# A change to a kernel

A Trainium2 kernel in raw Bass for eight cores. Each change is traced through the code before it is run; then its result is given, and at the end why.

## The inputs

The reference program's inputs, by name, type and shape, before any split over the cores:

~~~text
x: float32 [1, 2048, 256]
ctx_768: float32 [1, 1601, 192]
g_xattn: float32 [1]
g_ffn: float32 [1]
L0_xattn_Wq: float32 [256, 256]
L0_xattn_bq: float32 [256]
L0_xattn_Wk: float32 [192, 256]
L0_xattn_bk: float32 [256]
L0_xattn_Wv: float32 [192, 256]
L0_xattn_bv: float32 [256]
L0_xattn_Wo: float32 [256, 256]
L0_xattn_bo: float32 [256]
L0_ffn_router_W: float32 [2, 256, 6]
L0_ffn_router_b: float32 [2, 6]
L0_ffn_gate_bias: float32 [2, 6]
L0_ffn_exp_Wup: float32 [6, 256, 256]
L0_ffn_exp_bup: float32 [6, 256]
L0_ffn_exp_Wg: float32 [6, 256, 256]
L0_ffn_exp_bg: float32 [6, 256]
L0_ffn_exp_Wdown: float32 [6, 256, 256]
L0_ffn_exp_bdown: float32 [6, 256]
L0_ffn_share_Wup: float32 [256, 512]
L0_ffn_share_bup: float32 [512]
L0_ffn_share_Wg: float32 [256, 256]
L0_ffn_share_bg: float32 [256]
L0_ffn_share_Wdown: float32 [256, 256]
L0_ffn_share_bdown: float32 [256]
L0_ffn_norm_w: float32 [2, 256]
~~~

## The kernel

This version passes the check below. Parts that the changes do not touch are left out, as marked.

~~~python
from contextlib import ExitStack
import numpy as np
import concourse.bass as bass
from concourse import mybir
F32 = mybir.dt.float32
F32R = mybir.dt.float32r
ALU = mybir.AluOpType
ACT = mybir.ActivationFunctionType
AX = mybir.AxisListType
CORES = 8
P = 128
D = 256
C = D // P
NTOK = 2048
TOK = NTOK // CORES
TILES = TOK // P
DC = 192
DR = DC - P
KEYS = 1601
KPAD = KEYS + 1
KB = (KEYS + P - 1) // P
YN_HALF = (range(0, 7), range(7, KB))
SW = KEYS // 4
SB = [(0, SW), (SW, 2 * SW), (2 * SW, 3 * SW), (3 * SW, KPAD)]
TGRP = [range(0, 2), range(2, 6), range(6, 9), range(9, KB)]
NE = 6
ROUNDS = 2
UNITS = 2 + NE
SHARED = (1, 2)
DOWNS = UNITS - 1
DCOUNT = DOWNS - 1 + TILES
SCALE = 1.0 / float(np.sqrt(D // 8))
LN_EPS = 1e-5
RMS_EPS = 1e-6
A, B, E, A_LO = 0, 1, 2, 3
Y, YB, Y_LO, YE = 0, 1, 2, 3
PASSES = ((A, Y), (A_LO, Y), (A, Y_LO), (B, YB), (E, YE))
ONE_HI, ONE_LO = 64, 96
HI, LO = 0, 1
SUM_COL = DC
KW = 2 * P + DR
WQ = 0
WK = WQ + C * D
WV = WK + C * KW
WO = WV + C * D
WA = WO + C * D
WARM = 2 * P
ATT_PARTS = (slice(WQ, WV), slice(WV, WO), slice(WO, WA))
MAT = C * D
WMATS = [3, 4] + [3] * (NE - 1)
WSETS = len(WMATS)
LATE_SETS = (5, 6)
SPLIT_ORDER = [(0, 0), (1, 0), (0, 1), (1, 1), (1, 2), (2, 0), (3, 0), (2, 1), (0, 2), (4, 0), (3, 1), (1, 3),
               (5, 0), (4, 1), (2, 2), (6, 0), (5, 1), (3, 2), (6, 1), (4, 2), (5, 2), (6, 2)]
BEFORE_NORM = 5
BQ = 0
BU = BQ + C
BG = BU + C * UNITS
NCOL = BG + C * UNITS
R_RB = 0
R_GB = R_RB + NE * ROUNDS
R_G = R_GB + NE * ROUNDS
NROW = R_G + 2
W_HI, W_LO, W_HI2 = 0, 32, 64
TWO_HI, TWO_LO = 31, 96
LN_BANKS, Q_BANKS, Z_BANKS, VO_BANK = (0, 3), (1, 2), (0, 3, 1), 6
SCORE = ((4, 5, 6, 7), (0, 1, 2, 3))
SCORE_ORDER = [(0, 0), (1, 0), (0, 1), (1, 1), (0, 2), (0, 3), (1, 2), (1, 3)]
U_BANK, UT_BANK, OUT_BANK = (4, 7), 5, (6, 4)
H_BANKS, G_BANKS, D_BANKS, R_BANK = (0, 1, 2), (3, 4), (5, 6), 7
XS_BANKS = (D_BANKS[0], G_BANKS[1])
WARM_START, WARM_GAP, WARM_NORM = 22, 3, 16
def weight_set(k):
    return k if k < SHARED[1] else k - 1
def up_mat(k):
    return 1 if k == SHARED[1] else 0
def gate_mat(k):
    return 2 if k in SHARED else 1
def down_mat(k):
    return 3 if k in SHARED else 2
def down_index(r, k):
    return DOWNS * r + (0 if k == 0 else k - 1)
def expert(k):
    return 0 if k == 0 else k - len(SHARED)
def late_unit(k):
    return 0 if k == 3 else k - 2
def wait(eng, sem, value):
    if value > 0:
        eng.wait_ge(sem, value)
def build(nc, x, ctxT, ctx, w_att, b_o, w_ffn, cols, rows, w_router, b_down, norm_rows, out):
    with ExitStack() as stack:
        place = [(nc.sbuf_base + 31) // 32 * 32]
        def at(name, shape, dt, offset):
            return nc.alloc_sbuf_tensor_at(name, shape, dt, offset=offset)
        def sb(name, shape, dt=F32):
            size = 4 * int(np.prod(shape[1:]))
            t = at(name, shape, dt, place[0])
            place[0] += (size + 31) // 32 * 32
            return t
        def sem(name):
            return stack.enter_context(nc.semaphore(name))
        colp = sb("colp", [P, NCOL])
# ... lines 103 to 131 left out
        rt_eq = sb("rt_eq", [P, TILES, NE, NE])
        rt_s = sb("rt_s", [P, TILES])
        rt_w = sb("rt_w", [P, TILES, NE])
        rt_n = sb("rt_n", [P, TILES, NE])
        rt_wf = sb("rt_wf", [P, TILES, NE])
        x_in = sb("x_in", [P, TILES, D])
        u_low = at("u_low", [P, TILES, D], F32, place[0])
        x2 = sb("x2", [P, TILES, D])
        state = sb("state", [P, TILES, D])
        wa = sb("wa", [P, WA])
        bo_rows = sb("bo_rows", [P, C * D])
        wvo_hi = sb("wvo_hi", [P, C, D], F32R)
        wvo_lo = sb("wvo_lo", [P, C, D], F32R)
        yn_raw = at("yn_raw", [P, KB, 2, DC], F32, place[0])
        yn = sb("yn", [P, KB, 2, DC], F32R)
        u32 = at("u32", [P, TILES, D], F32, place[0])
        ln_xn = sb("ln_xn", [P, TILES, D])
        xn_t = sb("xn_t", [P, C, TOK])
        q32 = sb("q32", [P, C, TOK])
        zt = sb("zt", [P, 4, TOK], F32R)
        uT_hi = sb("uT_hi", [P, TILES, C, P], F32R)
        uT_lo = sb("uT_lo", [P, TILES, C, P], F32R)
        xT_hi = sb("xT_hi", [P, C, TOK], F32R)
        xT_lo = sb("xT_lo", [P, C, TOK], F32R)
        w_hi, w_lo, w_raw = {}, {}, {}
        def place_set(s):
            w_hi[s] = sb(f"w_hi{s}", [P, WMATS[s] * MAT], F32R)
            w_raw[s] = at(f"w_raw{s}", [P, WMATS[s] * MAT], F32, place[0])
            w_lo[s] = sb(f"w_lo{s}", [P, WMATS[s] * MAT], F32R)
        for s in range(WSETS):
            if s not in LATE_SETS:
                place_set(s)
        shared = place[0]
        yk = sb("yk", [P, 4, KPAD], F32R)
        end = place[0]
        place[0] = shared
        for s in LATE_SETS:
# ... lines 169 to 189 left out
        ps = stack.enter_context(nc.psum_tensor("ps", [P, 8, 512], F32))
        def router_part(first, square=False):
            n = TILES * NE * (NE if square else 1)
            part = ps[:, R_BANK, TOK + first:TOK + first + n]
            if square:
                return part.rearrange("p (t a b) -> p t a b", t=TILES, a=NE)
            return part.rearrange("p (t a) -> p t a", t=TILES)
        g_ps, b_ps = (router_part(TILES * NE * i) for i in range(2))
        gt_ps, eq_ps = (router_part(TILES * NE * (2 + NE * i), True) for i in range(2))
        c_ps = router_part(TILES * NE * (2 + 2 * NE))
        ld_cols, ld_rows, ld_norm, ld_bo, ld_small = (sem(n) for n in (
            "ld_cols", "ld_rows", "ld_norm", "ld_bo", "ld_small"))
        ld_x = sem("ld_x")
        ld_wa = [sem(f"ld_wa{n}") for n in range(len(ATT_PARTS))]
        ld_y = [sem(f"ld_y{b}") for b in range(len(SB))]
        ld_yn = [sem(f"ld_yn{h}") for h in range(2)]
        ld_w = [[sem(f"ld_w{s}_{m}") for m in range(WMATS[s])] for s in range(WSETS)]
        out_done = sem("out_done")
        zeroed, ident_done, warm_done, pads_done, tri_done, half_done, one_rows, twos, small_hi, small_lo = (sem(n) for n in (
            "zeroed", "ident_done", "warm_done", "pads_done", "tri_done", "half_done", "one_rows", "twos", "small_hi", "small_lo"))
        y_lo, ye_lo, yn_split_hi, yn_split_lo = (sem(n) for n in ("y_lo", "ye_lo", "yn_split_hi", "yn_split_lo"))
        y_hi = [sem(f"y_hi{b}") for b in range(len(SB))]
        w_split_hi = [sem(f"w_split_hi{s}") for s in range(WSETS)]
        w_split_lo = [sem(f"w_split_lo{s}") for s in range(WSETS)]
        tanh_done = sem("tanh_done")
        ln_st, ln_ag, ln_var, ln_rs, ln_done, lnT_mm, lnT_act, lnT_dve = (sem(n) for n in (
            "ln_st", "ln_ag", "ln_var", "ln_rs", "ln_done", "lnT_mm", "lnT_act", "lnT_dve"))
        q_mm, q_act, q_dve, z_mm, z_act, z_dve = (sem(n) for n in ("q_mm", "q_act", "q_dve", "z_mm", "z_act", "z_dve"))
        wvo_mm, wvo_sum, wvo_act, wvo_dve = (sem(n) for n in ("wvo_mm", "wvo_sum", "wvo_act", "wvo_dve"))
        s_mm, s_max, s_max4, s_neg, s_exp = (sem(n) for n in ("s_mm", "s_max", "s_max4", "s_neg", "s_exp"))
        t_mm, t_act, t_dve = (sem(n) for n in ("t_mm", "t_act", "t_dve"))
        sum_done, inv_done, gate_done, u_part, u_mm, u_dve, uT_mm, uT_act, uT_dve, o_mm, o_x2, x2_kept = (sem(n) for n in (
            "sum_done", "inv_done", "gate_done", "u_part", "u_mm", "u_dve", "uT_mm", "uT_act", "uT_dve", "o_mm", "o_x2", "x2_kept"))
        xT_mm, xs_act, xs_dve = (sem(n) for n in ("xT_mm", "xs_act", "xs_dve"))
        h_mm, h_act, h_dve, g_mm, g_act, a_mul, a_sum, a_act, a_dve, a_pool, d_mm = (sem(n) for n in (
            "h_mm", "h_act", "h_dve", "g_mm", "g_act", "a_mul", "a_sum", "a_act", "a_dve", "a_pool", "d_mm"))
        y_dve = [sem(f"y_dve{t}") for t in range(TILES)]
        r_mm, r_chain, r_tanh, r_sig, r_ready, wT_mm, wT_act = (sem(n) for n in (
            "r_mm", "r_chain", "r_tanh", "r_sig", "r_ready", "wT_mm", "wT_act"))
        eps_done, sq_act, ms_pool, y_norm, e_w, f_dve = (sem(n) for n in (
            "eps_done", "sq_act", "ms_pool", "y_norm", "e_w", "f_dve"))
        def f(ap):
            return ap.bitcast(F32)
        def mat(m):
            return slice(m * MAT, m * MAT + MAT)
        def raw_block(b):
            lo, hi = SB[b]
            return y_raw[:, 2 * lo:2 * hi].rearrange("p (h n) -> p h n", h=2)
        def yn_half(v, h):
            return v[:, YN_HALF[h][0]:YN_HALF[h][-1] + 1, :]
        def attended(t):
            return ps[:, OUT_BANK[t], TOK:TOK + D]
        def turned(t):
            return ps[:, XS_BANKS[t], 0:D].rearrange("p (c n) -> p c n", c=C)
        def activations(r, k):
            if k == UNITS - 1:
                return aa
            bank = G_BANKS[(UNITS * r + k) % 2]
            return ps[:, bank, 0:C * TOK].rearrange("p (c n) -> p c n", c=C)
        def down_place(r, k, t):
            if k == UNITS - 1:
                return (H_BANKS[(UNITS * r + k - 1) % 3], G_BANKS[0])[t], 0
            return D_BANKS[down_index(r, k) % 2], t * D
        block = stack.enter_context(nc.Block())
        @block.sync
        def _(sp):
            sp.dma_start(x_in[:], x.rearrange("(p t) d -> p t d", t=TILES)).then_inc(ld_x, 16)
            def attention_weights(n):
                sp.dma_start(wa[:, ATT_PARTS[n]], w_att[:, ATT_PARTS[n]]).then_inc(ld_wa[n], 16)
            def context_block(b):
                lo, hi = SB[b]
                sp.dma_start(y_raw[:, 2 * lo:2 * hi], ctxT[:, 2 * lo:2 * hi]).then_inc(ld_y[b], 16)
            attention_weights(0)
            sp.dma_start(colp[:], cols).then_inc(ld_cols, 16)
            context_block(0)
            context_block(1)
# ... lines 266 to 274 left out
            def weights(s, m):
                first = (sum(WMATS[:s]) + m) * MAT
                sp.dma_start(w_raw[s][:, mat(m)], w_ffn[:, first:first + MAT]).then_inc(ld_w[s][m], 16)
            for s, m in SPLIT_ORDER[:2]:
                weights(s, m)
# ... lines 280 to 295 left out
        def _(pool):
# ... lines 297 to 305 left out
            pool.wait_ge(pads_done, TILES)
            nc.gpsimd.memset(f(yk[DR:P, YE, :]), 1.0).then_inc(one_rows, 1)
            pool.wait_ge(one_rows, 1)
            pool.wait_ge(half_done, 1)
            def ln_root(n, t):
                pool.wait_ge(ln_var, TILES * n + t + 1)
                nc.gpsimd.tensor_tensor(rstd[:, n, t:t + 1], var[:, n, t:t + 1], half[:], ALU.pow).then_inc(ln_rs, 1)
# ... lines 313 to 325 left out
            for column in (TWO_HI, TWO_LO):
                nc.gpsimd.memset(wp[:, :, column:column + 1], 2.0).then_inc(twos, 1)
            pool.wait_ge(ye_lo, len(SB))
            for h in range(2):
                pool.wait_ge(yn_split_hi, h + 1)
                nc.gpsimd.tensor_tensor(yn_half(yn[:, :, LO, :], h), yn_half(yn_raw[:, :, LO, :], h), f(yn_half(yn[:, :, HI, :], h)),
                                        ALU.subtract).then_inc(yn_split_lo, 1)
            pool.wait_ge(ld_small, 96)
            by_half = wr[:].rearrange("p u c h e -> p h (u c) e")
# ... lines 335 to 338 left out
            nc.gpsimd.tensor_tensor(by_half[:, 1], raw, f(wr[:]).rearrange("p u c h e -> p h (u c) e")[:, 0],
                                    ALU.subtract).then_inc(small_lo, 1)
            pool.wait_ge(small_lo, 1)
            nc.gpsimd.tensor_copy(bd[0:W_HI2, :], f(bd_hi[0:W_HI2, :])).then_inc(small_lo, 1)
            pool.wait_ge(small_lo, 2)
            nc.gpsimd.tensor_tensor(bd[W_HI2:P, :], bd_raw[W_HI2:P, :], f(bd_hi[W_HI2:P, :]), ALU.subtract).then_inc(small_lo, 1)
            pool.wait_ge(small_lo, 3)
            def set_low(s, m):
                pool.wait_ge(w_split_hi[s], m + 1)
                nc.gpsimd.tensor_tensor(w_lo[s][:, mat(m)], w_raw[s][:, mat(m)], f(w_hi[s][:, mat(m)]),
                                        ALU.subtract).then_inc(w_split_lo[s], 1)
            for s, m in SPLIT_ORDER[:BEFORE_NORM]:
                set_low(s, m)
# ... lines 352 to 357 left out
            def norm_root(r, t):
                pool.wait_ge(sq_act, TILES * r + t + 1)
                nc.gpsimd.tensor_tensor(root[:, t:t + 1], sums[:, t:t + 1], half[:], ALU.pow).then_inc(ms_pool, 1)
            for r in range(ROUNDS):
                m = down_index(r, UNITS - 1)
                pool.wait_ge(a_act, C * m + 1)
                nc.gpsimd.tensor_tensor(a_lo[:, m % 3, 0], aa[:, 0], f(a_hi[:, m % 3, 0]), ALU.subtract).then_inc(a_pool, 1)
                for t in range(TILES):
                    if r:
                        pool.wait_ge(y_norm, t + 1)
                    norm_root(r, t)
        @block.scalar
        def _(act):
            def context_high(b):
                lo, hi = SB[b]
                act.wait_ge(ld_y[b], 16)
                nc.scalar.copy(yk[:, Y:YB + 1, lo:hi], raw_block(b)).then_inc(y_hi[b], 1)
            def rows_high(h):
                act.wait_ge(ld_yn[h], 16)
                nc.scalar.copy(yn_half(yn[:, :, HI, :], h), yn_half(yn_raw[:, :, LO, :], h)).then_inc(yn_split_hi, 1)
            def set_high(s, m):
                act.wait_ge(ld_w[s][m], 16)
                nc.scalar.copy(w_hi[s][:, mat(m)], w_raw[s][:, mat(m)]).then_inc(w_split_hi[s], 1)
            act.wait_ge(lnT_mm, 1)
            nc.scalar.copy(xn_t[:, 0, :], ps[:, LN_BANKS[0], 0:TOK]).then_inc(lnT_act, 1)
            act.wait_ge(ld_cols, 16)
            act.wait_ge(q_mm, 1)
            nc.scalar.activation(q32[:, 0, :], ps[:, Q_BANKS[0], 0:TOK], ACT.Identity, bias=colp[:, BQ:BQ + 1]).then_inc(q_act, 1)
            def keys_high(part):
                act.wait_ge(z_mm, part + 1)
                nc.scalar.copy(zt[:, part, :], ps[:, Z_BANKS[part], 0:TOK]).then_inc(z_act, 1)
            keys_high(A)
            keys_high(B)
            keys_high(E)
            context_high(2)
            context_high(3)
            rows_high(0)
            def exponent(t):
                act.wait_ge(s_neg, t + 1)
                first = SCORE[t][0]
                nc.scalar.activation(prob[t][:, 0:3 * SW].rearrange("p (b n) -> p b n", b=3), ps[:, first:first + 3, 0:SW],
                                     ACT.Exp, bias=negm[:, t:t + 1], scale=SCALE,
                                     accum_out=rsum[:, t:t + 1]).then_inc(s_exp, 1)
                nc.scalar.activation(prob[t][:, 3 * SW:KEYS], ps[:, first + 3, 0:KEYS - 3 * SW], ACT.Exp,
                                     bias=negm[:, t:t + 1], scale=SCALE,
                                     accum_out=rsum2[:, t:t + 1]).then_inc(s_exp, 1)
            def probs_high(t, i):
                n, k0 = len(TGRP[i]) * P, TGRP[i][0] * P
                act.wait_ge(t_mm, 4 * t + i + 1)
                nc.scalar.copy(pT_hi[t][:, k0:k0 + n], ps[:, SCORE[t][i], 0:n]).then_inc(t_act, 1)
            def values_high(t):
                act.wait_ge(uT_mm, t + 1)
                nc.scalar.copy(uT_hi[:, t], ps[:, UT_BANK, t * D:t * D + D].rearrange("p (c n) -> p c n", c=C)).then_inc(uT_act, 1)
            def sets_high(first, end):
                for s, m in SPLIT_ORDER[first:end]:
                    set_high(s, m)
# ... lines 414 to 417 left out
            exponent(1)
            act.wait_ge(ld_rows, 16)
            nc.scalar.activation(tanh_g[:], rowp[:, R_G:R_G + 2], ACT.Tanh).then_inc(tanh_done, 1)
            sets_high(0, 1)
# ... lines 422 to 425 left out
            probs_high(1, 3)
            act.wait_ge(wvo_sum, 1)
            nc.scalar.copy(wvo_hi[:], ps[:, VO_BANK, :].rearrange("p (c n) -> p c n", c=C)).then_inc(wvo_act, 1)
            sets_high(1, 3)
            act.wait_ge(half_done, 1)
            nc.scalar.activation(warm[:], half[:], ACT.Silu)
            sets_high(3, 5)
            values_high(1)
            sets_high(5, 11)
            def input_high(r, t):
                act.wait_ge(xT_mm, TILES * r + t + 1)
                nc.scalar.copy(xT_hi[:, :, t * P:t * P + P], turned(t)).then_inc(xs_act, 1)
            def keep_attended(t):
                act.wait_ge(xs_dve, TILES)
                nc.scalar.copy(x2[:, t, :], attended(t)).then_inc(x2_kept, 1)
            def after_up(r, k):
                n = UNITS * r + k
                wait(act, g_mm, n - 1)
                act.wait_ge(h_mm, n + 1)
                for c in range(C):
                    nc.scalar.activation(h_hi[:, n % 2, c, :], ps[:, H_BANKS[n % 3], c * TOK:c * TOK + TOK], ACT.Identity,
                                         bias=colp[:, BU + C * k + c:BU + C * k + c + 1]).then_inc(h_act, 1)
            def after_gate(r, k):
                n = UNITS * r + k
                wait(act, a_mul, C * (n - 1))
                act.wait_ge(g_mm, n + 1)
                for c in range(C):
                    nc.scalar.activation(sg[:, n % 2, c, :], ps[:, G_BANKS[n % 2], c * TOK:c * TOK + TOK], ACT.Silu,
                                         bias=colp[:, BG + C * k + c:BG + C * k + c + 1]).then_inc(g_act, 1)
            def activated_high(r, k):
                n, m = UNITS * r + k, down_index(r, k)
                if m >= 3:
                    round_, unit = divmod(m - 3, DOWNS)
                    act.wait_ge(d_mm, DCOUNT * round_ + unit + 1 + (TILES - 1 if unit == DOWNS - 1 else 0))
                if k == UNITS - 1:
                    for c in range(C):
                        act.wait_ge(a_mul, C * n + c + 1)
                        nc.scalar.copy(a_hi[:, m % 3, c], aa[:, c]).then_inc(a_act, 1)
                else:
                    if k == SHARED[1]:
                        act.wait_ge(a_sum, r + 1)
                    else:
                        act.wait_ge(a_mul, C * n + C)
                    nc.scalar.copy(a_hi[:, m % 3], activations(r, k)).then_inc(a_act, C)
            def squares(r, t):
                act.wait_ge(eps_done, 1)
                act.wait_ge(y_dve[t], DOWNS * (r + 1))
                nc.scalar.activation(sq[:, t, :], acc[:, t, :], ACT.Square, scale=1.0 / float(np.sqrt(D)), accum_out=sums[:, t:t + 1]).then_inc(sq_act, 1)
            LATER = [14, 15, 17, 18, 19, 20, 21, 22, 22]
            for r in range(ROUNDS):
# ... lines 476 to 484 left out
                for k in range(UNITS):
                    if k == 4:
                        act.wait_ge(wT_mm, r + 1)
                        nc.scalar.copy(wT[:], ps[:, R_BANK, 0:TOK]).then_inc(wT_act, 1)
                    if k < UNITS - 1:
                        after_up(r, k + 1)
# ... lines 491 to 493 left out
                    if k == 1:
                        act.wait_ge(r_sig, r + 1)
                        nc.scalar.activation(rt_w[:], rt_w[:], ACT.Tanh, scale=0.5).then_inc(r_tanh, 1)
                    if k == 3:
# ... lines 498 to 505 left out
        def _(dve):
            nc.vector.memset(f(warm_rows[:]), 1.0).then_inc(warm_done, 1)
            for t in range(TILES):
                if t == 0:
                    dve.wait_ge(ld_x, 16)
                nc.vector.bn_stats(bn6[:, 0, t, :], x_in[:, t, :]).then_inc(ln_st, 1)
                dve.wait_ge(ln_st, t + 1)
                nc.vector.bn_aggr(mv[:, 0, t, :], bn6[:, 0, t, :]).then_inc(ln_ag, 1)
                dve.wait_ge(ln_ag, t + 1)
                nc.vector.tensor_scalar(var[:, 0, t:t + 1], mv[:, 0, t, 1:2], LN_EPS, None, ALU.add).then_inc(ln_var, 1)
            def context_low_a(b):
                lo, hi = SB[b]
                dve.wait_ge(y_hi[b], 1)
                nc.vector.tensor_tensor(yk[:, Y_LO, lo:hi], raw_block(b)[:, 0], f(yk[:, Y, lo:hi]), ALU.subtract).then_inc(y_lo, 1)
            def context_low_b(b):
                lo, hi = SB[b]
                nc.vector.tensor_tensor(yk[0:DR, YE, lo:hi], raw_block(b)[0:DR, 1], f(yk[0:DR, YB, lo:hi]),
                                        ALU.subtract).then_inc(ye_lo, 1)
            for t in range(TILES):
                dve.wait_ge(ln_rs, t + 1)
                nc.vector.tensor_scalar(ln_xn[:, t, :], x_in[:, t, :], mv[:, 0, t, 0:1], rstd[:, 0, t:t + 1],
                                        ALU.subtract, ALU.mult).then_inc(ln_done, 1)
            dve.wait_ge(lnT_mm, C)
            nc.vector.tensor_copy(xn_t[:, 1, :], ps[:, LN_BANKS[1], 0:TOK]).then_inc(lnT_dve, 1)
            dve.wait_ge(ld_cols, 16)
            dve.wait_ge(q_mm, C)
            nc.vector.tensor_scalar(q32[:, 1, :], ps[:, Q_BANKS[1], 0:TOK], colp[:, BQ + 1:BQ + 2], None, ALU.add).then_inc(q_dve, 1)
            def keys_low(part, rows_, column):
                dve.wait_ge(z_act, part + 1)
                nc.vector.tensor_tensor(zt[rows_, column, :], ps[rows_, Z_BANKS[part], 0:TOK], f(zt[rows_, part, :]),
                                        ALU.subtract).then_inc(z_dve, 1)
            context_low_a(0)
            dve.wait_ge(one_rows, 1)
            context_low_b(0)
            keys_low(A, slice(0, P), A_LO)
            keys_low(B, slice(DR, P), B)
            keys_low(E, slice(ONE_LO, ONE_LO + 1), E)
            for b in (1, 2, 3):
                context_low_a(b)
                context_low_b(b)
            def bank_max(t, b):
                lo, hi = SB[b]
                dve.wait_ge(s_mm, SCORE_ORDER.index((t, b)) + 1)
                nc.vector.tensor_reduce(bmax[:, t, b:b + 1], ps[:, SCORE[t][b], 0:min(hi, KEYS) - lo], AX.X,
                                        ALU.max).then_inc(s_max, 1)
            def neg_max(t):
                dve.wait_ge(s_max, len(SB) * (t + 1))
                nc.vector.tensor_reduce(rmax[:, t:t + 1], bmax[:, t, :], AX.X, ALU.max).then_inc(s_max4, 1)
                dve.wait_ge(s_max4, t + 1)
                nc.vector.tensor_scalar(negm[:, t:t + 1], rmax[:, t:t + 1], -SCALE, None, ALU.mult).then_inc(s_neg, 1)
            def probs_low(t, i):
                n, k0 = len(TGRP[i]) * P, TGRP[i][0] * P
                dve.wait_ge(t_act, 4 * t + i + 1)
                nc.vector.tensor_tensor(pT_lo[t][:, k0:k0 + n], ps[:, SCORE[t][i], 0:n], f(pT_hi[t][:, k0:k0 + n]),
                                        ALU.subtract).then_inc(t_dve, 1)
            def weight_sum(t):
                return u32[:, t, SUM_COL:SUM_COL + 1]
            def total(t):
                one = slice(t, t + 1)
                dve.wait_ge(s_exp, 2 * t + 2)
                if t == 0:
                    dve.wait_ge(zeroed, 6)
                nc.vector.tensor_scalar(weight_sum(t), rsum[:, one], rsum2[:, one], None, ALU.add).then_inc(sum_done, 1)
            def inverse(t):
                one = slice(t, t + 1)
                dve.wait_ge(sum_done, t + 1)
                nc.vector.reciprocal(rinv[:, one], weight_sum(t)).then_inc(inv_done, 1)
                dve.wait_ge(inv_done, t + 1)
                if t == 0:
                    dve.wait_ge(tanh_done, 1)
                nc.vector.tensor_scalar(scale_out[:, one], rinv[:, one], tanh_g[:, 0:1], None, ALU.mult).then_inc(gate_done, 1)
            def values(t):
                dve.wait_ge(u_mm, t + 1)
                nc.vector.tensor_copy(u_low[:, t, 0:DC], ps[:, U_BANK[t], DC:2 * DC]).then_inc(u_part, 1)
                dve.wait_ge(u_part, t + 1)
                nc.vector.tensor_tensor(u32[:, t, 0:DC], ps[:, U_BANK[t], 0:DC], u_low[:, t, 0:DC], ALU.add).then_inc(u_dve, 1)
            def values_low(t):
                dve.wait_ge(uT_act, t + 1)
                nc.vector.tensor_tensor(uT_lo[:, t], ps[:, UT_BANK, t * D:t * D + D].rearrange("p (c n) -> p c n", c=C),
                                        f(uT_hi[:, t]), ALU.subtract).then_inc(uT_dve, 1)
            def residual(t):
                dve.wait_ge(o_mm, t + 1)
                dve.wait_ge(gate_done, t + 1)
                nc.vector.scalar_tensor_tensor(out=attended(t), in0=attended(t), scalar=scale_out[:, t:t + 1],
                                               in1=x_in[:, t, :], op0=ALU.mult, op1=ALU.add).then_inc(o_x2, 1)
                dve.wait_ge(o_x2, t + 1)
                nc.vector.bn_stats(bn6[:, 1, t, :], attended(t)).then_inc(ln_st, 1)
            def variance(t):
                dve.wait_ge(ln_st, TILES + t + 1)
                nc.vector.bn_aggr(mv[:, 1, t, :], bn6[:, 1, t, :]).then_inc(ln_ag, 1)
                dve.wait_ge(ln_ag, TILES + t + 1)
                nc.vector.tensor_scalar(var[:, 1, t:t + 1], mv[:, 1, t, 1:2], LN_EPS, None, ALU.add).then_inc(ln_var, 1)
            def normed(t):
                dve.wait_ge(ln_rs, TILES + t + 1)
                nc.vector.tensor_scalar(state[:, t, :], attended(t), mv[:, 1, t, 0:1], rstd[:, 1, t:t + 1],
                                        ALU.subtract, ALU.mult).then_inc(ln_done, 1)
            for t in range(TILES):
                for b in range(len(SB)):
# ... lines 604 to 615 left out
            dve.wait_ge(ld_bo, 16)
            nc.vector.tensor_tensor(ps[:, VO_BANK, :], ps[:, VO_BANK, :], bo_rows[:], ALU.add).then_inc(wvo_sum, 1)
            probs_low(1, 2)
            probs_low(1, 3)
            inverse(0)
            dve.wait_ge(wvo_act, 1)
            nc.vector.tensor_tensor(wvo_lo[:], ps[:, VO_BANK, :].rearrange("p (c n) -> p c n", c=C), f(wvo_hi[:]),
                                    ALU.subtract).then_inc(wvo_dve, 1)
            total(1)
            inverse(1)
# ... lines 626 to 633 left out
            def input_low(r, t):
                dve.wait_ge(xs_act, TILES * r + t + 1)
                nc.vector.tensor_tensor(xT_lo[:, :, t * P:t * P + P], turned(t), f(xT_hi[:, :, t * P:t * P + P]),
                                        ALU.subtract).then_inc(xs_dve, 1)
            def h_low(r, k):
                n = UNITS * r + k
                dve.wait_ge(h_act, C * n + C)
                for c in range(C):
                    nc.vector.scalar_tensor_tensor(out=h_lo[:, n % 2, c, :], in0=ps[:, H_BANKS[n % 3], c * TOK:c * TOK + TOK],
                                                   scalar=colp[:, BU + C * k + c:BU + C * k + c + 1],
                                                   in1=f(h_hi[:, n % 2, c, :]), op0=ALU.add, op1=ALU.subtract).then_inc(h_dve, 1)
            def activated(r, k):
                n, m = UNITS * r + k, down_index(r, k)
                if k == UNITS - 1:
                    wait(dve, a_pool, r)
                for c in range(C):
                    dve.wait_ge(g_act, C * n + (c + 1 if k in (SHARED[0], UNITS - 1) else C))
                    dst = as0[:, c, :] if k == SHARED[0] else activations(r, k)[:, c, :]
                    nc.vector.scalar_tensor_tensor(out=dst, in0=ps[:, H_BANKS[n % 3], c * TOK:c * TOK + TOK],
                                                   scalar=colp[:, BU + C * k + c:BU + C * k + c + 1],
                                                   in1=sg[:, n % 2, c, :], op0=ALU.add, op1=ALU.mult).then_inc(a_mul, 1)
            def shared_sum(r):
                dve.wait_ge(a_mul, C * (UNITS * r + SHARED[1]) + C)
                nc.vector.tensor_tensor(activations(r, SHARED[1]), activations(r, SHARED[1]), as0[:], ALU.add).then_inc(a_sum, 1)
            def activated_low(r, k):
                m = down_index(r, k)
                chunks = slice(1, C) if k == UNITS - 1 else slice(0, C)
                dve.wait_ge(a_act, C * m + C)
                nc.vector.tensor_tensor(a_lo[:, m % 3, chunks], activations(r, k)[:, chunks], f(a_hi[:, m % 3, chunks]),
                                        ALU.subtract).then_inc(a_dve, C)
            CHAIN = 13
            def link(instruction, r, step):
                instruction.then_inc(r_chain, 1)
                dve.wait_ge(r_chain, CHAIN * r + step)
            def selected(r):
                def per_tile(first):
                    return rowp[:, first + r * NE:first + r * NE + NE].unsqueeze(1).broadcast_to([P, TILES, NE])
# ... lines 671 to 676 left out
                link(nc.vector.tensor_tensor(g_ps, gates[:, :, NE:2 * NE], rt_g[:], ALU.add), r, 2)
                nc.vector.tensor_tensor(b_ps, g_ps, per_tile(R_GB), ALU.add).then_inc(r_chain, 1)
                link(nc.vector.tensor_tensor(rt_b[:], g_ps, per_tile(R_GB), ALU.add), r, 4)
                mine = b_ps.unsqueeze(3).broadcast_to([P, TILES, NE, NE])
# ... lines 681 to 684 left out
            def gate_difference(r):
                link(nc.vector.tensor_tensor(rt_eq[:], gt_ps, rt_eq[:], ALU.add), r, 8)
                link(nc.vector.tensor_reduce(rt_n[:], rt_eq[:], AX.X, ALU.add), r, 9)
                link(nc.vector.scalar_tensor_tensor(out=rt_w[:], in0=rt_n[:], scalar=2.0, in1=g_ps,
                                                    op0=ALU.is_lt, op1=ALU.mult), r, 10)
                link(nc.vector.tensor_reduce(rt_s[:], rt_w[:], AX.X, ALU.add), r, 11)
                nc.vector.scalar_tensor_tensor(out=rt_w[:], in0=g_ps, scalar=2.0,
                                               in1=rt_s[:].unsqueeze(2).broadcast_to([P, TILES, NE]),
                                               op0=ALU.mult, op1=ALU.subtract).then_inc(r_sig, 1)
                nc.vector.tensor_scalar(c_ps, rt_n[:], 2.0, 0.5, ALU.is_lt, ALU.mult).then_inc(r_chain, 1)
            def route(r):
# ... lines 696 to 699 left out
                nc.vector.scalar_tensor_tensor(out=rt_wf[:], in0=rt_w[:], scalar=1.0, in1=c_ps,
                                               op0=ALU.add, op1=ALU.mult).then_inc(r_chain, 1)
                dve.wait_ge(r_chain, CHAIN * r + CHAIN)
                if r == 0:
# ... lines 704 to 706 left out
                dve.wait_ge(r_ready, 2 * r + 1)
                nc.vector.tensor_tensor(wp[:, :, W_LO:W_LO + NE], rt_wf[:], wp[:, :, W_HI:W_HI + NE], ALU.subtract).then_inc(r_ready, 1)
            def accumulate(r, k, tiles=range(TILES)):
                m = down_index(r, k)
                if k == 0:
                    dve.wait_ge(ln_done if r == 0 else y_norm, 2 * TILES if r == 0 else TILES * r)
                    dve.wait_ge(r_chain, CHAIN * r + CHAIN)
                for t in tiles:
# ... lines 715 to 723 left out
                    if k == SHARED[1]:
                        nc.vector.tensor_tensor(acc[:, t, 0:D], part, acc[:, t, 0:D], ALU.add).then_inc(y_dve[t], 1)
                    else:
                        nc.vector.scalar_tensor_tensor(out=acc[:, t, 0:D], in0=part, scalar=rt_wf[:, t, expert(k):expert(k) + 1],
                                                       in1=before[:, t, 0:D], op0=ALU.mult, op1=ALU.add).then_inc(y_dve[t], 1)
            for r in range(ROUNDS):
                for t in range(TILES):
# ... lines 731 to 768 left out
            for t in range(TILES):
                dve.wait_ge(ms_pool, TILES * last + t + 1)
                dve.wait_ge(e_w, t + 1)
                nc.vector.scalar_tensor_tensor(out=x2[:, t, :], in0=state[:, t, :], scalar=root[:, t:t + 1], in1=x2[:, t, :],
                                               op0=ALU.mult, op1=ALU.add).then_inc(f_dve, 1)
        @block.tensor
        def _(pe):
            def passes(dst, pairs, start=False, stop=False):
                for i, (left, right) in enumerate(pairs):
                    last = nc.tensor.matmul(dst, left, right, start=(start and i == 0), stop=(stop and i == len(pairs) - 1))
                return last
            def with_moving_high(terms):
                return [pair for wh, wl, vh, vl in terms for pair in ((wh, vh), (wl, vh))]
            def with_moving_low(terms):
                return [(wh, vl) for wh, wl, vh, vl in terms]
            def with_stationary_high(terms):
                return [pair for wh, wl, vh, vl in terms for pair in ((wh, vh), (wh, vl))]
            def with_stationary_low(terms):
                return [(wl, vh) for wh, wl, vh, vl in terms]
            def keep_warm(n, bank):
                for _ in range(n):
                    nc.tensor.matmul(ps[:, bank, 0:WARM], warm_rows[:, 0:P], warm_rows[:], start=True, stop=True)
            pe.wait_ge(warm_done, 1)
            keep_warm(WARM_START, SCORE[0][3])
            pe.wait_ge(ident_done, 1)
            pe.wait_ge(ln_done, TILES)
            for t in range(TILES):
                for c in range(C):
                    m = nc.tensor.transpose(ps[:, LN_BANKS[c], t * P:t * P + P], ln_xn[:, t, c * P:c * P + P], ident[:])
                    if t == TILES - 1:
                        m.then_inc(lnT_mm, 1)
            keep_warm(WARM_GAP, SCORE[0][3])
            pe.wait_ge(ld_wa[0], 16)
            for e in range(C):
                for c in range(C):
                    if e == 0:
                        pe.wait_ge(lnT_act if c == 0 else lnT_dve, 1)
                    start = WQ + c * D + e * P
                    m = nc.tensor.matmul(ps[:, Q_BANKS[e], 0:TOK], wa[:, start:start + P], xn_t[:, c, :],
                                         start=(c == 0), stop=(c == C - 1))
                m.then_inc(q_mm, 1)
            keep_warm(WARM_GAP, SCORE[0][3])
            for part in (A, B, E):
                for c in range(C):
                    pe.wait_ge(q_act if c == 0 else q_dve, 1)
                    start = WK + c * KW + {A: 0, B: P, E: P + DR}[part]
                    m = nc.tensor.matmul(ps[:, Z_BANKS[part], 0:TOK], wa[:, start:start + P], q32[:, c, :],
                                         start=(c == 0), stop=(c == C - 1))
                m.then_inc(z_mm, 1)
            def value_weights():
                pe.wait_ge(ld_wa[1], 16)
                pe.wait_ge(ld_wa[2], 16)
                pe.wait_ge(t_dve, 4)
                for j in range(C):
                    for c in range(C):
                        start = WV + c * D + j * P
                        m = nc.tensor.matmul(ps[:, VO_BANK, j * D:j * D + D], wa[:, start:start + P], wa[:, WO + c * D:WO + c * D + D],
                                             start=(c == 0), stop=(c == C - 1))
                m.then_inc(wvo_mm, 1)
            def scores(t, b, which):
                lo, hi = SB[b]
                for n in which:
                    left, right = PASSES[n]
                    if t == 0:
                        if b == 0 and n == 0:
                            pe.wait_ge(z_act, 1)
                        if b == 0 and left in (A_LO, B, E):
                            pe.wait_ge(z_dve, {A_LO: 1, B: 2, E: 3}[left])
                        if n == 0:
                            pe.wait_ge(y_hi[b], 1)
# ... lines 839 to 855 left out
            def prob_transposes(t):
                pe.wait_ge(pads_done, TILES)
                for i, group in enumerate(TGRP):
                    pe.wait_ge(s_exp, 2 * t + (1 if (group[-1] + 1) * P <= 3 * SW else 2))
                    for n, kb in enumerate(group):
                        m = nc.tensor.transpose(ps[:, SCORE[t][i], n * P:n * P + P], prob[t][:, kb * P:kb * P + P], ident[:])
                    m.then_inc(t_mm, 1)
# ... lines 863 to 879 left out
            def value_transposes(t):
                pe.wait_ge(u_dve, t + 1)
                if t == 0:
                    pe.wait_ge(t_dve, 2)
                for c in range(C):
                    m = nc.tensor.transpose(ps[:, UT_BANK, t * D + c * P:t * D + c * P + P], u32[:, t, c * P:c * P + P], ident[:])
                m.then_inc(uT_mm, 1)
            def attention_out(t):
                pe.wait_ge(uT_act, t + 1)
                if t == 0:
                    pe.wait_ge(wvo_dve, 1)
                    pe.wait_ge(t_dve, 3)
                terms = [(uT_hi[:, t, c, :], uT_lo[:, t, c, :], wvo_hi[:, c, :], wvo_lo[:, c, :]) for c in range(C)]
                passes(attended(t), with_stationary_high(terms), start=True)
                pe.wait_ge(uT_dve, t + 1)
                passes(attended(t), with_stationary_low(terms), stop=True).then_inc(o_mm, 1)
            def input_transposes(r, t):
                if r == 0:
                    pe.wait_ge(ln_done, TILES + t + 1)
                    pe.wait_ge(t_dve, 4 * t + 4)
                else:
                    pe.wait_ge(y_norm, TILES * (r - 1) + t + 1)
                for c in range(C):
                    m = nc.tensor.transpose(ps[:, XS_BANKS[t], c * P:c * P + P], state[:, t, c * P:c * P + P], ident[:])
                m.then_inc(xT_mm, 1)
# ... lines 905 to 920 left out
            def w(s, m, c, e):
                start = (m * C + c) * D + e * P
                return w_hi[s][:, start:start + P], w_lo[s][:, start:start + P]
# ... lines 924 to 988 left out
            def gates(t):
                return ps[:, R_BANK, t * P:t * P + 2 * NE]
            def gates_of_high(r, t):
                pe.wait_ge(xs_act, TILES * r + t + 1)
                if r == 0:
                    pe.wait_ge(small_lo, 1)
                else:
                    pe.wait_ge(wT_act, r)
                for c in range(C):
                    nc.tensor.matmul(gates(t), xT_hi[:, c, t * P:t * P + P], wr[:, r, c, :, :].rearrange("p h e -> p (h e)"),
                                     start=(c == 0), stop=False)
            def gates_of_low(r, t):
                pe.wait_ge(xs_dve, TILES * r + t + 1)
                for c in range(C):
                    m = nc.tensor.matmul(gates(t)[:, 0:NE], xT_lo[:, c, t * P:t * P + P], wr[:, r, c, HI, :],
                                         start=False, stop=(c == C - 1))
                m.then_inc(r_mm, 1)
            def router_weights(r):
                pe.wait_ge(r_ready, 2 * (r + 1))
                for t in range(TILES):
                    m = nc.tensor.transpose(ps[:, R_BANK, t * P:t * P + P], wp[:, t, :], ident[:])
                m.then_inc(wT_mm, 1)
# ... lines 1011 to 1030 left out
def kernel(**inputs):
# ... lines 1032 to 1034 left out
    def rows_by_partition(w):
        k = w.shape[0] // P
        return w.reshape(k, P, w.shape[1]).transpose(1, 0, 2).reshape(P, k * w.shape[1])
    def columns(v):
        return v.reshape(-1, C, P).transpose(2, 0, 1).reshape(P, -1)
    y = a["ctx_768"][0]
    yT = np.zeros((DC, KPAD), y.dtype)
    yT[:, :KEYS] = y.T
    ctxT = np.stack([yT[:P], np.concatenate([yT[P:], yT[P:]])], axis=1)
    ctxT = np.concatenate([ctxT[:, :, lo:hi].reshape(P, -1) for lo, hi in SB], axis=1)
    ctx = np.zeros((KB * P, DC), y.dtype)
    ctx[:KEYS] = y
    ctx = ctx.reshape(KB, P, DC).transpose(1, 0, 2)
    wk, bk = a["L0_xattn_Wk"].T, a["L0_xattn_bk"]
    keys = np.zeros((D, KW), wk.dtype)
    keys[:, :DC], keys[:, DC:DC + DR], keys[:, DC + ONE_HI], keys[:, DC + ONE_LO] = wk, wk[:, P:], bk, bk
    wv = np.zeros((D, D), wk.dtype)
    wv[:, :DC], wv[:, SUM_COL] = a["L0_xattn_Wv"].T, a["L0_xattn_bv"]
    w_att = np.concatenate([rows_by_partition(w) for w in (
        a["L0_xattn_Wq"], keys, wv, a["L0_xattn_Wo"])], axis=1)
    experts = [[a["L0_ffn_exp_Wup"][e], a["L0_ffn_exp_Wg"][e], a["L0_ffn_exp_Wdown"][e]] for e in range(NE)]
    shared = [a["L0_ffn_share_Wup"][:, 0:D], a["L0_ffn_share_Wup"][:, D:2 * D], a["L0_ffn_share_Wg"], a["L0_ffn_share_Wdown"]]
    ws = sum([experts[0], shared] + experts[1:], [])
    w_ffn = np.concatenate([rows_by_partition(m) for m in ws], axis=1)
    sbg = a["L0_ffn_share_bg"]
    bup, bg = a["L0_ffn_exp_bup"], a["L0_ffn_exp_bg"]
    cols = np.concatenate([columns(v) for v in (
        a["L0_xattn_bq"], bup[:1], a["L0_ffn_share_bup"], bup[1:], bg[:1], sbg, sbg, bg[1:])], axis=1)
    rows = np.concatenate([a["L0_ffn_router_b"].reshape(-1), a["L0_ffn_gate_bias"].reshape(-1), a["g_xattn"], a["g_ffn"]])[None, :]
    w_router = a["L0_ffn_router_W"].reshape(ROUNDS, C, P, NE).transpose(2, 0, 1, 3).reshape(P, -1)
    repeated = {"ctxT": ctxT, "ctx": ctx, "w_att": w_att, "b_o": a["L0_xattn_bo"][None, :], "w_ffn": w_ffn, "cols": cols,
                "rows": rows, "w_router": w_router,
                "b_down": np.concatenate([a["L0_ffn_exp_bdown"], a["L0_ffn_share_bdown"][None]]),
                "norm_rows": a["L0_ffn_norm_w"].reshape(1, -1)}
    assert w_att.shape == (P, WA) and cols.shape == (P, NCOL) and rows.shape == (1, NROW)
    repeated = {k: np.ascontiguousarray(v) for k, v in repeated.items()}
    x = a["x"][0]
    in_maps = [{"x": np.ascontiguousarray(x[i * TOK:(i + 1) * TOK]), **repeated} for i in range(CORES)]
    nc = bacc.Bacc("TRN2", target_bir_lowering=False, num_devices=CORES)
    args = [nc.dram_tensor(k, v.shape, mybir.dt.from_np(v.dtype), kind="ExternalInput").ap() for k, v in in_maps[0].items()]
    o = nc.dram_tensor("out", (TOK, D), F32, kind="ExternalOutput").ap()
# ... lines 1076 to 1079 left out
~~~

## The check

Each version is built for the chip and then run in the instruction-level simulator with its race detector on. The run must end, and the outputs must be finite and agree with the reference within bounds. A version can fail by a data race, a semaphore race, a deadlock, NaN or inf, wrong values, a read of memory that it has not written, or a refusal by the build. The simulator fills memory that was never written with NaN and refuses most reads of bytes that still belong to an earlier tile.

## Change 1, to the kernel above

~~~diff
--- before.py
+++ after.py
@@ -63,13 +63,13 @@
 NROW = R_G + 2
 W_HI, W_LO, W_HI2 = 0, 32, 64
 TWO_HI, TWO_LO = 31, 96
-LN_BANKS, Q_BANKS, Z_BANKS, VO_BANK = (0, 3), (1, 2), (0, 3, 1), 6
+LN_BANKS, QK_BANKS, Z_BANKS, ZB_BANKS, VO_BANK = (0, 3), (1, 2), (0, 3, 1), (4, 5, 6), 6
 SCORE = ((4, 5, 6, 7), (0, 1, 2, 3))
 SCORE_ORDER = [(0, 0), (1, 0), (0, 1), (1, 1), (0, 2), (0, 3), (1, 2), (1, 3)]
 U_BANK, UT_BANK, OUT_BANK = (4, 7), 5, (6, 4)
 H_BANKS, G_BANKS, D_BANKS, R_BANK = (0, 1, 2), (3, 4), (5, 6), 7
 XS_BANKS = (D_BANKS[0], G_BANKS[1])
-WARM_START, WARM_GAP, WARM_NORM = 22, 3, 16
+WARM_START, WARM_GAP, WARM_NORM = 17, 3, 16
 def weight_set(k):
     return k if k < SHARED[1] else k - 1
 def up_mat(k):
@@ -147,7 +147,8 @@
         u32 = at("u32", [P, TILES, D], F32, place[0])
         ln_xn = sb("ln_xn", [P, TILES, D])
         xn_t = sb("xn_t", [P, C, TOK])
-        q32 = sb("q32", [P, C, TOK])
+        wqk = sb("wqk", [P, C, KW])
+        zb = sb("zb", [P, 3])
         zt = sb("zt", [P, 4, TOK], F32R)
         uT_hi = sb("uT_hi", [P, TILES, C, P], F32R)
         uT_lo = sb("uT_lo", [P, TILES, C, P], F32R)
@@ -214,7 +215,8 @@
         tanh_done = sem("tanh_done")
         ln_st, ln_ag, ln_var, ln_rs, ln_done, lnT_mm, lnT_act, lnT_dve = (sem(n) for n in (
             "ln_st", "ln_ag", "ln_var", "ln_rs", "ln_done", "lnT_mm", "lnT_act", "lnT_dve"))
-        q_mm, q_act, q_dve, z_mm, z_act, z_dve = (sem(n) for n in ("q_mm", "q_act", "q_dve", "z_mm", "z_act", "z_dve"))
+        qk_mm, qk_act, qk_dve, zb_mm, zb_dve, z_mm, z_act, z_dve = (sem(n) for n in (
+            "qk_mm", "qk_act", "qk_dve", "zb_mm", "zb_dve", "z_mm", "z_act", "z_dve"))
         wvo_mm, wvo_sum, wvo_act, wvo_dve = (sem(n) for n in ("wvo_mm", "wvo_sum", "wvo_act", "wvo_dve"))
         s_mm, s_max, s_max4, s_neg, s_exp = (sem(n) for n in ("s_mm", "s_max", "s_max4", "s_neg", "s_exp"))
         t_mm, t_act, t_dve = (sem(n) for n in ("t_mm", "t_act", "t_dve"))
@@ -378,14 +380,15 @@
             def set_high(s, m):
                 act.wait_ge(ld_w[s][m], 16)
                 nc.scalar.copy(w_hi[s][:, mat(m)], w_raw[s][:, mat(m)]).then_inc(w_split_hi[s], 1)
+            act.wait_ge(qk_mm, 1)
+            nc.scalar.copy(wqk[:, 0, :], ps[:, QK_BANKS[0], 0:KW]).then_inc(qk_act, 1)
             act.wait_ge(lnT_mm, 1)
             nc.scalar.copy(xn_t[:, 0, :], ps[:, LN_BANKS[0], 0:TOK]).then_inc(lnT_act, 1)
-            act.wait_ge(ld_cols, 16)
-            act.wait_ge(q_mm, 1)
-            nc.scalar.activation(q32[:, 0, :], ps[:, Q_BANKS[0], 0:TOK], ACT.Identity, bias=colp[:, BQ:BQ + 1]).then_inc(q_act, 1)
             def keys_high(part):
+                act.wait_ge(zb_dve, part + 1)
                 act.wait_ge(z_mm, part + 1)
-                nc.scalar.copy(zt[:, part, :], ps[:, Z_BANKS[part], 0:TOK]).then_inc(z_act, 1)
+                nc.scalar.activation(zt[:, part, :], ps[:, Z_BANKS[part], 0:TOK], ACT.Identity,
+                                     bias=zb[:, part:part + 1]).then_inc(z_act, 1)
             keys_high(A)
             keys_high(B)
             keys_high(E)
@@ -525,15 +528,18 @@
                 dve.wait_ge(ln_rs, t + 1)
                 nc.vector.tensor_scalar(ln_xn[:, t, :], x_in[:, t, :], mv[:, 0, t, 0:1], rstd[:, 0, t:t + 1],
                                         ALU.subtract, ALU.mult).then_inc(ln_done, 1)
+            dve.wait_ge(qk_mm, C)
+            nc.vector.tensor_copy(wqk[:, 1, :], ps[:, QK_BANKS[1], 0:KW]).then_inc(qk_dve, 1)
             dve.wait_ge(lnT_mm, C)
             nc.vector.tensor_copy(xn_t[:, 1, :], ps[:, LN_BANKS[1], 0:TOK]).then_inc(lnT_dve, 1)
-            dve.wait_ge(ld_cols, 16)
-            dve.wait_ge(q_mm, C)
-            nc.vector.tensor_scalar(q32[:, 1, :], ps[:, Q_BANKS[1], 0:TOK], colp[:, BQ + 1:BQ + 2], None, ALU.add).then_inc(q_dve, 1)
+            for part in (A, B, E):
+                dve.wait_ge(zb_mm, part + 1)
+                nc.vector.tensor_copy(zb[:, part:part + 1], ps[:, ZB_BANKS[part], 0:1]).then_inc(zb_dve, 1)
             def keys_low(part, rows_, column):
                 dve.wait_ge(z_act, part + 1)
-                nc.vector.tensor_tensor(zt[rows_, column, :], ps[rows_, Z_BANKS[part], 0:TOK], f(zt[rows_, part, :]),
-                                        ALU.subtract).then_inc(z_dve, 1)
+                nc.vector.scalar_tensor_tensor(out=zt[rows_, column, :], in0=ps[rows_, Z_BANKS[part], 0:TOK],
+                                               scalar=zb[rows_, part:part + 1], in1=f(zt[rows_, part, :]),
+                                               op0=ALU.add, op1=ALU.subtract).then_inc(z_dve, 1)
             context_low_a(0)
             dve.wait_ge(one_rows, 1)
             context_low_b(0)
@@ -790,6 +796,21 @@
                     nc.tensor.matmul(ps[:, bank, 0:WARM], warm_rows[:, 0:P], warm_rows[:], start=True, stop=True)
             pe.wait_ge(warm_done, 1)
             keep_warm(WARM_START, SCORE[0][3])
+            def key_columns(part):
+                return WK + {A: 0, B: P, E: P + DR}[part]
+            def query_bias(part):
+                for c in range(C):
+                    first = key_columns(part) + c * KW
+                    m = nc.tensor.matmul(ps[:, ZB_BANKS[part], 0:1], wa[:, first:first + P], colp[:, BQ + c:BQ + c + 1],
+                                         start=(c == 0), stop=(c == C - 1))
+                m.then_inc(zb_mm, 1)
+            pe.wait_ge(ld_wa[0], 16)
+            for e in range(C):
+                for c in range(C):
+                    first = WQ + c * D + e * P
+                    m = nc.tensor.matmul(ps[:, QK_BANKS[e], 0:KW], wa[:, first:first + P], wa[:, WK + c * KW:WK + c * KW + KW],
+                                         start=(c == 0), stop=(c == C - 1))
+                m.then_inc(qk_mm, 1)
             pe.wait_ge(ident_done, 1)
             pe.wait_ge(ln_done, TILES)
             for t in range(TILES):
@@ -797,24 +818,20 @@
                     m = nc.tensor.transpose(ps[:, LN_BANKS[c], t * P:t * P + P], ln_xn[:, t, c * P:c * P + P], ident[:])
                     if t == TILES - 1:
                         m.then_inc(lnT_mm, 1)
-            keep_warm(WARM_GAP, SCORE[0][3])
-            pe.wait_ge(ld_wa[0], 16)
-            for e in range(C):
-                for c in range(C):
-                    if e == 0:
+            pe.wait_ge(ld_cols, 16)
+            query_bias(A)
+            keep_warm(2, SCORE[0][3])
+            for part in (A, B, E):
+                for c in range(C):
+                    if part == A:
+                        pe.wait_ge(qk_act if c == 0 else qk_dve, 1)
                         pe.wait_ge(lnT_act if c == 0 else lnT_dve, 1)
-                    start = WQ + c * D + e * P
-                    m = nc.tensor.matmul(ps[:, Q_BANKS[e], 0:TOK], wa[:, start:start + P], xn_t[:, c, :],
-                                         start=(c == 0), stop=(c == C - 1))
-                m.then_inc(q_mm, 1)
-            keep_warm(WARM_GAP, SCORE[0][3])
-            for part in (A, B, E):
-                for c in range(C):
-                    pe.wait_ge(q_act if c == 0 else q_dve, 1)
-                    start = WK + c * KW + {A: 0, B: P, E: P + DR}[part]
-                    m = nc.tensor.matmul(ps[:, Z_BANKS[part], 0:TOK], wa[:, start:start + P], q32[:, c, :],
+                    first = key_columns(part) - WK
+                    m = nc.tensor.matmul(ps[:, Z_BANKS[part], 0:TOK], wqk[:, c, first:first + P], xn_t[:, c, :],
                                          start=(c == 0), stop=(c == C - 1))
                 m.then_inc(z_mm, 1)
+                if part != A:
+                    query_bias(part)
             def value_weights():
                 pe.wait_ge(ld_wa[1], 16)
                 pe.wait_ge(ld_wa[2], 16)
@@ -1051,7 +1068,7 @@
     wv = np.zeros((D, D), wk.dtype)
     wv[:, :DC], wv[:, SUM_COL] = a["L0_xattn_Wv"].T, a["L0_xattn_bv"]
     w_att = np.concatenate([rows_by_partition(w) for w in (
-        a["L0_xattn_Wq"], keys, wv, a["L0_xattn_Wo"])], axis=1)
+        a["L0_xattn_Wq"].T, keys, wv, a["L0_xattn_Wo"])], axis=1)
     experts = [[a["L0_ffn_exp_Wup"][e], a["L0_ffn_exp_Wg"][e], a["L0_ffn_exp_Wdown"][e]] for e in range(NE)]
     shared = [a["L0_ffn_share_Wup"][:, 0:D], a["L0_ffn_share_Wup"][:, D:2 * D], a["L0_ffn_share_Wg"], a["L0_ffn_share_Wdown"]]
     ws = sum([experts[0], shared] + experts[1:], [])
~~~

### Trace

**Step 1. The diff, hunk by hunk.**
- Constants: `Q_BANKS` becomes `QK_BANKS = (1, 2)`; new `ZB_BANKS = (4, 5, 6)`; `WARM_START` 22 → 17.
- SBUF: `q32` [P,2,256] is replaced by `wqk` [P,2,320] and `zb` [P,3].
- Semaphores: `q_mm, q_act, q_dve` go; `qk_mm, qk_act, qk_dve, zb_mm, zb_dve` come.
- Scalar: copies bank 1 to `wqk[:, 0, :]`; loses its `ld_cols` wait; `keys_high` adds `zb` as bias.
- Vector: copies bank 2 to `wqk[:, 1, :]`, three `zb` copies, `keys_low` with a scalar; loses its `ld_cols` wait.
- Tensor: weight product into banks 1 and 2, `query_bias` into banks 4, 5, 6, keys from `wqk` and `xn_t`.
- Host: `Wq` is stored transposed.

**Step 2. Algebra.** The old code formed q[e] = Σ_d Wq[d,e]·xn[d] + bq[e], then z[k] = Σ_e keys[e,k]·q[e]. The new product contracts over the row of `Wq.T`, which is e. For output chunk `e=1`, `c=0`, the stationary slice is columns 128..255 of row chunk 0: Wq.T[e in 0..127, d in 128..255]. The moving slice is `wa[:, WK:WK+320]`, keys rows 0..127. The `c=1` trip starts at 512+128 and WK+320, the second row chunk of both. Bank 2 therefore holds (Wq·keys)[128..255, :], which goes to `wqk[:, 1, :]`. It later meets `xn_t[:, 1, :]`, the same d chunk. The orders agree.

**Step 3. Bias.** `columns` puts bq chunk c in column c, and `BQ = 0`. `query_bias(E)`, `c=1`, starts at WK+192+320 and ends at WK+640 = WV, inside `wa`. It yields Σ_e keys[e,k]·bq[e], which is the missing term, also for rows 64 and 96 that carry bk. For the key matmuls, `first = key_columns(part) - WK` is 0, 128, 192; the last slice ends at 320 = KW. No column falls outside `wqk`.

**Step 4. Operand rules.** The product writes 320 fp32 columns, below the 512 of one bank; the bias writes one. All operands are plain F32 in SBUF. `keys_low` has one PSUM tensor, one SBUF tensor and an SBUF pointer scalar. Rows are 0..127, 64..127 and 96, and `zb[rows_]` starts where `zt[rows_]` starts. With only one SBUF tensor input, the hang condition in the Trainium skill's VectorE page has no first instruction here. The same instruction form with ADD then SUBTRACT serves `h_low`.

**Step 5. Loads.** `ATT_PARTS[0]` is WQ to WV, so `ld_wa[0]` covers both product operands and the bias's stationary slices. Is `colp` loaded when read? PE waits `ld_cols, 16` before `query_bias(A)`. Scalar's later biases from `colp` come after its `z_mm` wait, which PE raises after that load wait. Vector's come after `zb_mm` ≥ 1. The removed waits are thus replaced by transitive ones.

**Step 6. Banks 0 to 3.** Part A writes bank 0 and needs the LN reader gone: `pe.wait_ge(lnT_act if c == 0 else lnT_dve, 1)`, c=0, precedes the write. Part B writes bank 3, after `lnT_dve`. Part E writes bank 1, read earlier by Scalar for `wqk`; `qk_act` was awaited at part A. Bank 2 is released by `qk_dve`. During the transposes into banks 0 and 3, the readers of banks 1 and 2 touch other banks.

**Step 7. Banks 4, 5, 6.** In the printed lines `keep_warm` uses bank 7 only. While Vector reads bank 4, PE is in bank 7, 0, 3 or 5. When does a score first overwrite bank 4? `scores(0,0)`, n=0, waits `z_act` ≥ 1; `keys_high(A)` waited `zb_dve` ≥ 1. That closes bank 4.

Bank 5 is next, in `scores(0,1)`. Its `zb` copy precedes all `keys_low` calls on Vector. An A_LO pass of block 0 waits `z_dve` ≥ 1, raised by `keys_low(A)`, issued after all three copies. The Trainium skill's PSUM page calls VectorE's queue strict FIFO, and the pass for E needs `z_dve` 3, behind `z_act` 3 and `zb_dve` 3. The order in which passes are called is in partly left-out lines of scores. If block 0's passes run before block 1 starts, banks 5 and 6 are both free with explicit semaphores. Bank 6 is also reached only at (0,2), fifth in `SCORE_ORDER`.

**Step 8. Read after write on `zb`.** Vector writes `zb[:, part]` and reads it itself as a scalar. Queue order alone would not do, since the VectorE page warns of stale [P,1] operands. The chain is `zb_dve` part+1 → Scalar's wait in `keys_high` → `z_act` part+1 → `dve.wait_ge(z_act, part + 1)`. For part B: two copies done, `zb_dve` = 2, `z_act` = 2. The chain holds for all three. Scalar's own pointer read has the direct wait. Neither engine reads its Z bank alongside the other, because `keys_low` follows `z_act`.

**Step 9. `wqk` and `xn_t` before the key matmuls.** With `part == A`, c=0 awaits `qk_act` and `lnT_act`; c=1 awaits `qk_dve` and `lnT_dve`. Parts B and E inherit them. Each of these semaphores has one increment of 1. `qk_mm` reaches 1 after bank 1's group, 2 after bank 2's, matching waits 1 and C.

**Step 10. Deadlock.** PE's product needs only `warm_done` and `ld_wa[0]`. Vector raises `ln_done` before waiting `qk_mm`, so the PE transposes can run. Vector then waits `lnT_mm` 2, copies, and waits `zb_mm` 1. PE's part A wants `qk_dve` and `lnT_dve`, both raised before that `zb_mm` wait. `zb_mm` 2 and 3 follow B and E on PE with no new PE wait between. Scalar waits `qk_mm` then `lnT_mm`, in PE's order. No cycle appears.

**Step 11. Values.** High is the rounding of ps + zb; low is ps + zb minus that high, so the split still reconstructs the sum. Reassociating full F32 products changes only rounding.

**Step 12. Space.** `q32` took 2048 bytes; `wqk` takes 2560 and `zb` 32, growth 544. The total cannot be formed with allocations left out. `ln_xn` and `u32` still share their own offset. The semaphores listed in the print come to about 140.

**Step 13. Weighing.** No fault was found in the printed lines. The riskiest new access is the reuse of the bias banks by the scores. Bank 4 is closed by `act.wait_ge(zb_dve, part + 1)`; banks 5 and 6 rest on the `z_dve` waits in `scores`, whose calling order is partly unseen. The remaining exposure is that order and the space total. A pass is expected.

Verdict before the run: it passes the check (chance of passing: 88 in 100).

### Result

The version passed the check.

## Why change 1 passed

A near version failed with a data race:

~~~text
PsumBankConflict: PSUM bank conflict (core 0): PE WRITE(ps) and the earlier DVE READ(ps) both use PSUM bank 4, partitions 0-31, and nothing orders them: the earlier instruction is DVE instruction #12 and engine PE is only synchronized with DVE instructions through #11.
Prior Instruction I-629 : DVE TensorCopy wait:S[zb_mm]>=1 out=[dt.float32@zb_98_set:[[3, 128], [1, 1]]] in=[dt.float32@ps_set+2048:[[4096, 128], [1, 1]]]  update:S[zb_dve]++1
[cut]
~~~

From that version to this one:

~~~diff
--- before.py
+++ after.py
@@ -64,5 +64,5 @@
 W_HI, W_LO, W_HI2 = 0, 32, 64
 TWO_HI, TWO_LO = 31, 96
-LN_BANKS, QK_BANKS, Z_BANKS, ZB_BANK, VO_BANK = (0, 3), (1, 2), (0, 3, 1), 4, 6
+LN_BANKS, QK_BANKS, Z_BANKS, ZB_BANKS, VO_BANK = (0, 3), (1, 2), (0, 3, 1), (4, 5, 6), 6
 SCORE = ((4, 5, 6, 7), (0, 1, 2, 3))
 SCORE_ORDER = [(0, 0), (1, 0), (0, 1), (1, 1), (0, 2), (0, 3), (1, 2), (1, 3)]
@@ -535,5 +535,5 @@
             for part in (A, B, E):
                 dve.wait_ge(zb_mm, part + 1)
-                nc.vector.tensor_copy(zb[:, part:part + 1], ps[:, ZB_BANK, part:part + 1]).then_inc(zb_dve, 1)
+                nc.vector.tensor_copy(zb[:, part:part + 1], ps[:, ZB_BANKS[part], 0:1]).then_inc(zb_dve, 1)
             def keys_low(part, rows_, column):
                 dve.wait_ge(z_act, part + 1)
@@ -802,5 +802,5 @@
                 for c in range(C):
                     first = key_columns(part) + c * KW
-                    m = nc.tensor.matmul(ps[:, ZB_BANK, part:part + 1], wa[:, first:first + P], colp[:, BQ + c:BQ + c + 1],
+                    m = nc.tensor.matmul(ps[:, ZB_BANKS[part], 0:1], wa[:, first:first + P], colp[:, BQ + c:BQ + c + 1],
                                          start=(c == 0), stop=(c == C - 1))
                 m.then_inc(zb_mm, 1)
~~~

The easiest place to break was `query_bias(B)`. PE issues it right after part B's key matmuls with no wait on `zb_dve`, so Vector may still be reading part A's bias.

The near version kept all three biases in `ZB_BANK` 4, at columns `part:part + 1`. Its message names the Vector copy waiting `S[zb_mm]>=1`, which reads `ps_set+2048`. That is bank 4, column 0, part A's copy. The PE write is unnamed; likely it is `query_bias(B)` at column 1. Separate columns do not help. The message applies the rule by bank and partitions, and the skill's PSUM page states the same rule per bank and quadrant.

Here `ps[:, ZB_BANKS[part], 0:1]`, with `(4, 5, 6)`, sends the three biases to different banks, so the later ones need no wait. Reuse of bank 4 by block 0's scores is held by `pe.wait_ge(z_act, 1)` behind `act.wait_ge(zb_dve, part + 1)`. Reuse of banks 5 and 6 is likely held by the `z_dve` waits in `scores`. Their calling order is left out.

On a chip. No chip run of this version is shown, and a pass in the simulator leaves that open.

The trace in hindsight. The forecast was right. Step 7 decided it, through separate bias banks and guarded reuse, but it never asked outright whether the next bias write could meet the previous copy.

Step 2 is false in "starts at 512+128": `WQ + c * D + e * P` gives 256+128 = 384.

Step 7 is false in "PE is in bank 7, 0, 3 or 5": nothing in part E waits for `zb_dve`, so banks 1 and 6 are possible too. Neither is bank 4.

Step 7 on banks 5 and 6 rested on the left-out order of score passes, and step 12 could not form the space total. The pass settles both for the build and simulator only.

To carry over. When several small matmul results are produced and copied out in turn without a wait back to PE, check that each has its own PSUM bank. Separate columns of one bank do not keep PE's next write apart from Vector's read.
